# A change to a kernel

A Trainium2 kernel in raw Bass. Each change is traced through the code before it is run; then its result is given, and at the end why.

## The inputs

The reference program's inputs, by name, type and shape:

~~~text
x: float32 [2, 1024, 256]
ctx_1024: float32 [2, 64, 256]
L0_attn_W_in: float32 [256, 64]
L0_attn_b_in: float32 [64]
L0_attn_W_gate: float32 [256, 256]
L0_attn_b_gate: float32 [256]
L0_attn_W_out: float32 [256, 256]
L0_attn_b_out: float32 [256]
L0_attn_A: float32 [64, 64]
L0_attn_Bm: float32 [64, 64]
L0_attn_C: float32 [256, 64]
L0_attn_D: float32 [256, 64]
L0_xattn_Wq: float32 [256, 256]
L0_xattn_bq: float32 [256]
L0_xattn_Wk: float32 [256, 256]
L0_xattn_bk: float32 [256]
L0_xattn_Wv: float32 [256, 256]
L0_xattn_bv: float32 [256]
L0_xattn_Wo: float32 [256, 256]
L0_xattn_bo: float32 [256]
L0_ffn_Wr: float32 [256, 8]
L0_ffn_br: float32 [8]
L0_ffn_W_up: float32 [4, 256, 682]
L0_ffn_b_up: float32 [4, 682]
L0_ffn_W_down: float32 [8, 682, 256]
L0_ffn_b_down: float32 [8, 256]
~~~

## The kernel

This version passes the check below. Parts that the changes do not touch are left out, as marked.

~~~python
from contextlib import ExitStack
import concourse.bass as bass
from concourse import mybir
def decoder_block(
    nc, x, ctx, w_in, b_in, w_gate, b_gate, w_out, b_out, a_mat, b_mat, c_mat, d_mat,
    wq, bq, wk, bk, wv, bv, wo, bo, wr, br, w_up, b_up, w_down, b_down, out,
):
    F32, F32R, BF16 = mybir.dt.float32, mybir.dt.float32r, mybir.dt.bfloat16
    F16 = mybir.dt.float16
    I32, U32 = mybir.dt.int32, mybir.dt.uint32
    ALU, ACT, AX = mybir.AluOpType, mybir.ActivationFunctionType, mybir.AxisListType
    B, T, D = x.shape
    P = 128
    KC = D // P
    TOK = B * T
    L = 8
    CH = T // L
    NT = TOK // P
    NB = 4
    BLK = TOK // NB
    TPB = BLK // P
    NS = w_in.shape[1]
    SE = ctx.shape[1]
    DK = 16
    HD = D // DK
    PR = HD // 2
    E = wr.shape[1]
    TOP = TOK // E
# ... lines 29 to 31 left out
    FC = -(-F // P)
    FP = FC * P
    FR = F - (FC - 1) * P
    assert 3 * FR + 2 == P
    RW = D + E
# ... lines 37 to 39 left out
    HIGH_ROUNDS = 7
    KQ = 3 * 32
    PAIR = 2
# ... lines 43 to 49 stand in the diff
    SOFTMAX_AT = (slice(0, NT - TPB), slice(NT - TPB, NT))
    es = ExitStack()
    with es:
        def dram(name, shape):
            return nc.dram_tensor(name, shape, F32, kind="Internal").ap()
        routed = dram("routed_rows", (TOK, RW))
        summed = dram("summed_rows", (TOK, D))
        top = [16512]
        def place(name, shape, dt, at=None):
            size = 2 if dt in (BF16, F16) else 4
            for s in shape[1:]:
                size *= s
            size = -(-size // 32) * 32
            if at is None:
                at = top[0]
                top[0] += size
            assert at + size <= 229344, (name, at + size)
            t = nc.alloc_sbuf_tensor_at(name, shape, dt, offset=at)
            offset_of[name] = at
            end_of[name] = at + size
            return t
        offset_of, end_of = {}, {}
        ident = place("ident", [P, P], F32)
# ... lines 73 to 78 left out
        pidx = place("pidx", [P, 1], I32)
        pbits = place("pbits", [P, 8], I32)
        pf = place("pf", [P, 8], F32)
        col_i = place("col_i", [P, P], I32)
        col_f = place("col_f", [P, P], F32)
        colm_i = place("colm_i", [P, P], I32)
        col7_f = place("col7_f", [P, P], F32)
# ... lines 86 to 92 stand in the diff
        reset_g = place("reset_g", [P, E, NT], BF16)
        reset_e = place("reset_e", [P, E * B, NT // B], BF16)
        tok_i = place("tok_i", [P, NT], I32)
        junk_m = place("junk_m", [P, 1], F32)
        step_f = place("step_f", [P, NT], F32)
        chunk_start = place("chunk_start", [P, B], F32)
        col8_i = place("col8_i", [P, P], I32)
        digit_b = place("digit_b", [P, 16, PAIR], F16)
# ... lines 101 to 106 stand in the diff
        stack_sign = place("stack_sign", [P, 2], F32)
        stack_one = place("stack_one", [P, 2], F32)
        b_in_c = place("b_in_c", [P, 1], F32)
# ... lines 110 to 124 left out
        X = place("X", [P, NT, RW], F32)
# ... lines 126 to 192 left out
        idx = place("idx", [P, NT], I32)
        XG = place("XG", [P, NT, RW], F32)
        FTH = place("FTH", [P, 4, KC, TOP], F32R, offset_of["X"])
        FTL = place("FTL", [P, 4, KC, TOP], F32R, end_of["FTH"])
        MH = place("MH", [P, 4, FC, TOP], F32R)
        ML = place("ML", [P, 4, FC, TOP], F32R)
        OHH = place("OHH", [P, PAIRS, NT, 16, PAIR], F16, offset_of["MH"] + 2 * FC * TOP * 4)
        OHL = place("OHL", [P, PAIRS, NT, 16, PAIR], F16, end_of["OHH"])
        OHT = place("OHT", [P, PAIRS, NT, 16, PAIR], F16, end_of["OHL"])
        token_b = place("token_b", [P, NT, PR_ROWS], F16, offset_of["MH"] + FC * TOP * 4)
        assert end_of["OHT"] <= end_of["MH"]
        WUR = place("WUR", [P, 2, KC, FP], F32)
        WUH = place("WUH", [P, 2, KC, FP], F32R)
        WUL = place("WUL", [P, 2, KC, FP], F32R)
        WDR = place("WDR", [P, 2, FC, D], F32)
        WDH = place("WDH", [P, 3, FC, D], F32R)
        WDL = place("WDL", [P, 3, FC, D], F32R)
# ... lines 210 to 225 stand in the diff
        bits = place("bits", [P, 2, P], I32)
        HV = place("HV", [P, P], F32)
        LV = place("LV", [P, P], F32)
# ... lines 229 to 237 left out
        low_end = place("low_end", [P, 4], I32)
        thr_i = place("thr_i", [P, 1], I32)
# ... lines 240 to 245 left out
        cie = place("cie", [P, E * B, NT // B], BF16)
        cxg = place("cxg", [P, E, NT], BF16)
        cxe = place("cxe", [P, E, NT], BF16)
# ... lines 249 to 257 stand in the diff
        high_part = bank[7][:, 384:385].bitcast(I32)
        ident_e = bank[7][:, 392:392 + E]
        def sem(name):
            return es.enter_context(nc.semaphore(name))
# ... lines 262 to 404 left out
        def bank_of(name):
            return bank[turn_of[name][0]]
# ... lines 407 to 409 left out
        def wait_moved(eng, name):
            k, u = turn_of[name]
            eng.wait_ge(moved[k], u + 1)
        def wait_up_low(eng, g):
            eng.wait_ge(*((wu_lo_pool, 1) if g == 0 else (wu_lo_dve, g)))
        def wait_down_low(eng, e):
            eng.wait_ge(*((wd_lo, e + 1) if e < LOW_BY_DVE else (wd_lo_dve, e + 1 - LOW_BY_DVE)))
        def phase2_over(eng):
            wait_moved(eng, ("lgt", NB - 1))
        def sem_filled(name):
            return filled[turn_of[name][0]]
        def sem_moved(name):
            return moved[turn_of[name][0]]
# ... lines 423 to 453 left out
        ath_made = sem("ath_made")
        lm_made, ex_made, s2_made, routed_made = [
            sem(n) for n in ("lm_made", "ex_made", "s2_made", "routed_made")]
        routed_out, summed_out = sem("routed_out"), sem("summed_out")
        cand_made, cnt_act, rest_made = sem("cand_made"), sem("cnt_act"), sem("rest_made")
        cnt_made, rt_made, prefix_in, slots_made, onehot_made, lh_made = [
            sem(n) for n in ("cnt_made", "rt_made", "prefix_in", "slots_made", "onehot_made", "lh_made")]
        gathered = [sem(f"gathered{e}") for e in range(E)]
        first_rows_in = sem("first_rows_in")
        scattered = [sem(f"scattered{e}") for e in range(E)]
        wu_in, wd_in = [sem("wu_in0"), sem("wu_in1")], [sem("wd_in0"), sem("wd_in1")]
        wd_masked, wu_zero, stack_masks = sem("wd_masked"), sem("wu_zero"), sem("stack_masks")
        wu_hi, wu_lo_pool, wu_lo_dve = sem("wu_hi"), sem("wu_lo_pool"), sem("wu_lo_dve")
        wd_hi, wd_lo, wd_lo_dve = sem("wd_hi"), sem("wd_lo"), sem("wd_lo_dve")
        fth_made = sem("fth_made")
        mid_made, mh_made = sem("mid_made"), sem("mh_made")
# ... lines 470 to 476 stand in the diff
            def link(ins):
                count[0] += 1
                ins.then_inc(s, 1)
                eng.wait_ge(s, count[0])
# ... lines 481 to 485 left out
        def _(sp):
            xr = by_tiles(x.rearrange("b t d -> (b t) d"))
            for n in range(NB):
# ... lines 489 to 491 left out
                sp.dma_start(X[:, TPB * n:TPB * (n + 1), 0:D], xr[:, b, j0:j0 + TPB, :]).then_inc(x_in[n], 16)
# ... lines 493 to 495 left out
            with nc.allow_non_contiguous_dma(reason="short bias columns"):
# ... lines 497 to 504 left out
                sp.dma_start(bv_all[:], bv.rearrange("(a n) -> a n", a=1).to_broadcast([P, D])).then_inc(kv_in, 16)
# ... lines 506 to 552 left out
            def load_up(g):
# ... lines 554 to 557 left out
                sp.dma_start(WUR[:, g % 2, :, 0:F], wu).then_inc(wu_in[g % 2], 16)
# ... lines 559 to 578 left out
            for b in range(B):
                sp.dma_start(by_tiles(summed)[:, b], X[:, NT // B * b:NT // B * (b + 1), 0:D]).then_inc(summed_out, 16)
            sp.wait_ge(routed_made, 1)
            for b in range(B):
                sp.dma_start(by_tiles(routed)[:, b], X[:, NT // B * b:NT // B * (b + 1), :]).then_inc(routed_out, 16)
# ... lines 584 to 586 left out
                load_down(2 * g - 1)
                load_down(2 * g)
            load_down(E - 1)
# ... lines 590 to 596 stand in the diff
                by_act = LAST_GROUPS[LAST_BY_ACT][0]
                if 2 * q < by_act:
                    sp.wait_ge(ln3_out, 2 * q + 2)
                else:
                    sp.wait_ge(ln3_out_dve, 2 * q + 2 - by_act)
                sp.dma_start(os_[:, 2 * q:2 * q + 2, :], Y[:, 2 * q:2 * q + 2, :]).then_inc(y_out, 16)
# ... lines 603 to 606 left out
        def _(pool):
# ... lines 608 to 611 left out
            link(pool.memset(ident[:], 0.0))
            pool.affine_select(out=ident[:], in_=ident[:], compare_op=ALU.not_equal, fill=1.0,
                               base=0, pattern=[[-1, P]], channel_multiplier=1).then_inc(ident_made, 1)
            pool.wait_ge(ident_made, 1)
            link(pool.memset(mx_s[NS:P, 0:NS], 0.0))
            pool.tensor_copy(mx_s[NS:P, NS:P], ident[NS:P, NS:P]).then_inc(mx_made, 1)
# ... lines 618 to 646 left out
            for base in (0, -2):
                link(pool.affine_select(out=sel_s[:], in_=sel_s[:], compare_op=ALU.not_equal, fill=1.0, base=base,
                                        pattern=[[-4, PR], [-1, 2], [0, SE]], channel_multiplier=1))
# ... lines 650 to 670 left out
            for c in range(KC):
                wait_moved(pool, ("kt", c))
                for b in range(B):
                    pool.tensor_tensor(
                        KM[:, b, c], kt_s[:, c, b * SE:(b + 1) * SE].unsqueeze(1).to_broadcast([P, HD // KC, SE]),
                        mask_hi3[:].unsqueeze(2).to_broadcast([P, HD // KC, SE]), ALU.mult).then_inc(km_made, 1)
# ... lines 677 to 679 left out
            pool.tensor_tensor(kl_s[:], kf_s[:], kh_s[:].bitcast(F32), ALU.subtract).then_inc(kl_made, 1)
            pool.wait_ge(kl_made, 1)
            def scale(k, width=1, shifted=True):
# ... lines 683 to 688 left out
                if shifted:
                    pool.tensor_scalar(shift[:, k:k + 1], mean_var[:, k, 0:1], rstd[:, k:k + 1], -1.0,
                                       ALU.mult, ALU.mult).then_inc(ln_scale, 1)
            for g in UNITS:
# ... lines 693 to 702 left out
                if live(g, "z2"):
# ... lines 704 to 706 left out
                    if t < BY_POOL:
                        pool.tensor_scalar(X[:, t, 0:D], X[:, t, 0:D], mean_var[:, k, 0:1], rstd[:, k:k + 1],
                                           ALU.subtract, ALU.mult).then_inc(ln2_out, 1)
            phase2_over(pool)
            pool.memset(WUR[:, :, :, F + 2 * FR:FP], 0.0).then_inc(wu_zero, 1)
            def up_low(g):
                pool.wait_ge(wu_hi, g + 1)
                pool.tensor_tensor(WUL[:, g % 2], WUR[:, g % 2], WUH[:, g % 2].bitcast(F32), ALU.subtract)\
                    .then_inc(wu_lo_pool, 1)
            def down_low(e):
                pool.wait_ge(wd_hi, e + 1)
                if e >= 3:
                    wait_filled(pool, ("dn", e - 3, 1))
                last = WDR[:, e % 2, FC - 1]
                pool.tensor_scalar(last, last, stack_low[:, 1:2], None, ALU.mult).then_inc(wd_masked, 1)
                pool.tensor_tensor(WDL[:, e % 3, 0:FC - 1], WDR[:, e % 2, 0:FC - 1],
                                   WDH[:, e % 3, 0:FC - 1].bitcast(F32), ALU.subtract)
                pool.wait_ge(wd_masked, e + 1)
# ... lines 725 to 730 stand in the diff
            wait_moved(pool, ("idx", 0))
            pool.wait_ge(routed_out, 16 * B)
            pool.wait_ge(summed_out, 16 * B)
            for s in range(NT):
                if s % (2 * PAIR) == 0:
                    wait_moved(pool, ("idx", s // (2 * PAIR)))
# ... lines 737 to 743 stand in the diff
                for h in range(2):
                    wait_moved(pool, ("dn", e, h))
# ... lines 746 to 767 stand in the diff
            with nc.allow_non_contiguous_dma(reason="short bias columns"):
                act.wait_ge(win_zero, 1)
                act.dma_start(win_s[:, :, NS:P], w_in.rearrange("(c p) n -> p c n", p=P)).then_inc(win_in, 16)
# ... lines 771 to 774 left out
            def whole(w, src, arrived):
                act.wait_ge(arrived, 16)
                act.activation(w[0][:], src[:], ACT.Copy).then_inc(w_hi, 1)
            whole(WIN, win_s, win_in)
            def x_high(n):
                for c in range(KC):
                    wait_filled(act, ("xt", n, c))
                    act.activation(XH[:, n, c], bank_of(("xt", n, c))[:], ACT.Copy).then_inc(xh_made, 1)
            x_high(0)
            for n in range(NB):
# ... lines 785 to 789 left out
                act.activation(HU[NS:P, n * BLK:(n + 1) * BLK], bank_of(("u", n))[NS:P, :], ACT.Identity,
                               bias=b_in_c[NS:P, :]).then_inc(sem_moved(("u", n)), 1)
                m = POWERS[n]
                wait_filled(act, ("tw", m))
                act.activation(TW[:, n + 1, :], bank[5][0:NS, 0:NS], ACT.Copy).then_inc(moved[5], 1)
# ... lines 795 to 797 left out
            def gate_out(g):
                n, c = g // 2, g % 2
                wait_filled(act, ("gate", g))
                act.activation(G[:, n, c], bank_of(("gate", g))[:], ACT.Sigmoid,
                               bias=b_gate_c[:, c:c + 1]).then_inc(sem_moved(("gate", g)), 1)
            for i in range(L):
                if POWER_AT.get(i, 256) < 256:
                    m = POWER_AT[i]
                    wait_filled(act, ("tw", m))
                    act.activation(TW[:, 4 + i, :], bank[5][0:NS, 0:NS], ACT.Copy).then_inc(moved[5], 1)
                if i == 0:
                    act.wait_ge(bias1_in, 16 * 3)
                if i == 1:
                    wait_filled(act, "cd")
                    act.activation(cdt_s[:], bank[0][:, 0:D], ACT.Copy).then_inc(moved[0], 1)
                    wait_filled(act, "ctx")
                    for c in range(KC):
                        got = bank[1][:, c * P:(c + 1) * P].rearrange("p (b s) -> p b s", b=B)
                        last = act.activation(ctd_s[:, c], got.unsqueeze(2).to_broadcast([P, B, 2, SE]), ACT.Copy)
                    last.then_inc(moved[1], 1)
                if i == 4:
                    wait_filled(act, "w1")
                    act.activation(W1[:], bank[3][:, 0:D], ACT.Copy).then_inc(moved[3], 1)
# ... lines 821 to 825 left out
            for k in range(len(LEVELS)):
# ... lines 827 to 834 left out
                if k == 2:
                    wait_moved(act, ("kt", 0))
                    wait_moved(act, ("kt", 1))
                    got = kt_s[:].rearrange("p c (b s) -> p c b s", b=B)
# ... lines 839 to 841 left out
                if k == 3:
                    act.wait_ge(kf_made, 2)
                    act.activation(kh_s[:], kf_s[:], ACT.Copy).then_inc(kh_made, 1)
# ... lines 845 to 851 left out
            def exps(m, j):
# ... lines 853 to 861 left out
                act.activation(PT[m % 2][:, j, :], bank_of(("sc", m, j))[:], ACT.Exp, scale=SCALE)\
                    .then_inc(sem_moved(("sc", m, j)), 1)
# ... lines 864 to 866 left out
            for g in UNITS:
# ... lines 868 to 915 left out
                if n is not None:
# ... lines 917 to 919 left out
                    act.activation(LGT[:], bank_of(("lg", n))[:, 0:P], ACT.Copy).then_inc(sem_moved(("lg", n)), 1)
                if live(g, "x2t"):
# ... lines 922 to 925 left out
                    act.activation(X2T[:, t % TPB, :], bank_of(("x2t", t))[:, 0:D], ACT.Copy)\
                        .then_inc(sem_moved(("x2t", t)), 1)
# ... lines 928 to 932 left out
            act.activation(X[:, :, D:RW], S2[:], ACT.Copy).then_inc(routed_made, 1)
# ... lines 934 to 944 left out
            def up_high(g, part=None):
# ... lines 946 to 951 left out
                if part is None:
                    act.activation(WUH[:, g % 2], WUR[:, g % 2], ACT.Copy).then_inc(wu_hi, 1)
# ... lines 954 to 977 left out
            def middle_high(e, p):
# ... lines 979 to 990 left out
                if p < FPAIRS - 1:
                    act.activation(MH[:, e % 4, 2 * p:2 * p + 2], mid, ACT.Copy).then_inc(mh_made, 1)
# ... lines 993 to 996 left out
            for step in expert_steps:
                e = step[1]
                if step[0] == "gt":
                    if e == 0:
                        wait_filled(act, "first_rows")
                        act.activation(FTH[:, 0, :, 0:P], bank_of("first_rows")[:, 0:TOP].rearrange("p (c n) -> p c n", c=KC),
                                       ACT.Copy).then_inc(fth_made, 1)
# ... lines 1004 to 1006 left out
                    got = bank_of(step)[:, :].rearrange("p (c n) -> p c n", c=KC)
                    at = slice(P if e == 0 else 0, TOP)
                    act.activation(FTH[:, e % 4, :, at], got[:, :, at], ACT.Copy).then_inc(fth_made, 1)
# ... lines 1010 to 1014 left out
                        up_high(e // GS + 1)
            for h in range(2):
# ... lines 1017 to 1026 stand in the diff
        def _(pe):
            order = [0] * 8
            def turn(name):
                k, u = turn_of[name]
                assert order[k] == u, name
# ... lines 1032 to 1044 left out
            def keep_busy(b, n):
                for _ in range(n):
                    pe.matmul(bank[b][:, :], ones_b[:], ones_b[:].unsqueeze(1).to_broadcast([P, 4, P]),
                              start=True, stop=True)
# ... lines 1049 to 1063 left out
            def x_transposed(n):
                pe.wait_ge(x_in[n], 16)
                for c in range(KC):
# ... lines 1067 to 1069 left out
                    last.then_inc(sem_filled(("xt", n, c)), 1)
# ... lines 1071 to 1074 left out
            for n in range(NB):
                if n + 1 < NB:
                    x_transposed(n + 1)
                if n == 0:
                    pe.wait_ge(ab_in, 48)
                    o = turn("ab")
                    pe.transpose(o[0:NS, 0:P], ab_s[:, :], ident[:]).then_inc(filled[3], 1)
# ... lines 1082 to 1088 left out
                ]).then_inc(sem_filled(("u", n)), 1)
# ... lines 1090 to 1110 left out
            def gate_half(g, half):
# ... lines 1112 to 1117 left out
                if half == 1:
                    last.then_inc(sem_filled(("gate", g)), 1)
            for i in range(L):
# ... lines 1121 to 1123 left out
                pe.matmul(o[0:NS, 0:B * CH], ab_s[:], hu4[:, :, i, :], start=True, stop=True)\
                    .then_inc(sem_filled(("step", i)), 1)
# ... lines 1126 to 1259 left out
            def attention_out(t):
# ... lines 1261 to 1264 left out
                ]).then_inc(sem_filled(("z2", t)), 1)
            def x2_transposed(t):
# ... lines 1267 to 1270 left out
                last.then_inc(sem_filled(("x2t", t)), 1)
            def logits(n, parts):
# ... lines 1273 to 1281 left out
                if TPB - 1 in parts:
                    last.then_inc(sem_filled(("lg", n)), 1)
            def logits_transposed(n):
                o = turn(("lgt", n))
                wait_moved(pe, ("lg", n))
                pe.transpose(o[:, 0:P], LGT[:], ident[:]).then_inc(sem_filled(("lgt", n)), 1)
# ... lines 1288 to 1330 left out
            pe.transpose(o[:, 0:P], S2[:].rearrange("p t e -> p (t e)"), ident[:]).then_inc(filled[0], 1)
            pe.wait_ge(masks_made, 1)
            for r in range(ROUNDS):
# ... lines 1334 to 1336 left out
                pe.wait_ge(cnt_made, r + 1)
                pe.matmul(o[:, 0:3], same_expert[:], cnt[:, r, :], start=False, stop=True)\
                    .then_inc(sem_filled(("tot", r)), 1)
            pe.wait_ge(rt_made, 1)
            o = turn("thr")
            pe.matmul(o[:, 0:E], ones_f[:], rt[:], start=True, stop=True).then_inc(filled[3], 1)
            pe.wait_ge(prefix_in, 1)
# ... lines 1344 to 1354 left out
            pe.matmul(second, ones_b[:], first_rows.to_broadcast([P, E, NT // B]), start=False, stop=False)
            pe.matmul(o[:, 0:P], ones_b[:], rows_g, start=False, stop=True).then_inc(filled[5], 1)
            def slot_numbers(k):
                o = turn(("ids", k))
                pe.wait_ge(onehot_made, k + 1)
                for t in range(NT):
                    last = pe.matmul(o[0:PR_ROWS, 0:PR_ROWS], OHH[:, k, t].rearrange("p s e -> p (s e)"),
                                     OHT[:, k, t].rearrange("p s e -> p (s e)"), start=(t == 0), stop=(t == NT - 1))
                last.then_inc(sem_filled(("ids", k)), 1)
# ... lines 1364 to 1382 stand in the diff
                    pe.wait_ge(first_rows_in, 16)
                    for c in range(KC):
                        last = pe.transpose(o[:, c * P:(c + 1) * P], XG[:, 0, c * P:(c + 1) * P], ident[:])
                    last.then_inc(sem_filled("first_rows"), 1)
                o = turn(("gt", e))
                pe.wait_ge(gathered[e], 16 if e == 0 else 32)
                for c in range(KC):
                    for h in range(1 if e == 0 else 0, 2):
                        last = pe.transpose(o[:, (2 * c + h) * P:(2 * c + h + 1) * P],
                                            XG[:, 2 * e + h, c * P:(c + 1) * P], ident[:])
                last.then_inc(sem_filled(("gt", e)), 1)
            def up(e, p):
# ... lines 1395 to 1419 left out
                last.then_inc(sem_filled(("up", e, p)), 1)
            def down(e):
                pe.wait_ge(wd_hi, e + 1)
                wait_down_low(pe, e)
                for h, p in ((0, 0), (1, 0), (0, 1), (0, 2), (1, 1), (1, 2)):
                    o = turn(("dn", e, h)) if p == 0 else bank_of(("dn", e, h))
# ... lines 1426 to 1436 left out
            for kind, *at in expert_steps:
                {"gt": tokens, "up": up, "dn": down}[kind](*at)
                if (kind, *at) == ("up", 0, 0):
                    slot_numbers(PAIRS - 1)
# ... lines 1441 to 1455 stand in the diff
                    pe.matmul(o[:, at], ROWS[0][:, t], OUTH[:, 0], start=True, stop=False)
                    pe.matmul(o[:, at], ROWS[0][:, t], OUTL[:, 0], start=False, stop=False)
# ... lines 1458 to 1465 stand in the diff
            link = chain(dve, dve_step)
            def low(w, src, n):
                dve.wait_ge(w_hi, n)
                dve.tensor_tensor(w[1][:], src[:], w[0][:].bitcast(F32), ALU.subtract).then_inc(w_lo, 1)
            low(WIN, win_s, 1)
            def x_low(n):
                for c in range(KC):
                    dve.wait_ge(xh_made, KC * n + c + 1)
                    dve.tensor_tensor(XL[:, n, c], bank_of(("xt", n, c))[:], XH[:, n, c].bitcast(F32), ALU.subtract)\
                        .then_inc(sem_moved(("xt", n, c)), 1)
            def head_rows():
# ... lines 1477 to 1479 left out
                link(dve.tensor_copy(col_f[:], col_i[:]))
                link(dve.tensor_copy(pf[:, 0:2], pbits[:, 0:2]))
# ... lines 1482 to 1502 left out
            def masks(part):
                if part == 0:
# ... lines 1505 to 1509 left out
                    link(dve.tensor_copy(pf[:, 6:7], pidx[:]))
                if part == 1:
                    dve.tensor_copy(pf[:, 2:6], pbits[:, 2:6])
                    link(dve.tensor_copy(ident_b[:], ident[:]))
                if part == 3:
                    for b in range(B):
                        dve.tensor_scalar(chunk_start[:, b:b + 1], pf[:, 6:7], float(L), float(b * T), ALU.mult,
                                          ALU.add)
                    dve.tensor_scalar(pf[:, 1:2], pf[:, 3:4], 2.0, pf[:, 5:6], ALU.mult, ALU.add)
                    link(dve.tensor_copy(col7_f[:], colm_i[:]))
                if part == 2:
                    link(dve.tensor_copy(step_f[:], tok_i[:]))
                    for b in range(B):
                        at = slice(b * NT // B, (b + 1) * NT // B)
# ... lines 1524 to 1535 stand in the diff
                if part == 9:
                    dve.tensor_scalar(junk_m[:], col_f[:, 0:1], 0.0, None, ALU.mult).then_inc(masks_made, 1)
            def between_steps(i):
# ... lines 1539 to 1541 left out
            for i in range(L):
                name = ("step", i)
                wait_filled(dve, name)
                got = bank_of(name)[0:NS, 0:B * CH].rearrange("p (b c) -> p b c", b=B)
                dst = hu4[:, :, i + 1, :] if i + 1 < L else HS[:, :, 1:CH + 1]
                dve.tensor_copy(dst, got).then_inc(sem_moved(name), 1)
# ... lines 1548 to 1551 left out
            for k, d in enumerate(LEVELS):
# ... lines 1553 to 1558 left out
                dve.tensor_tensor(HS[:, :, 1 + d:CH + 1], HS[:, :, 1 + d:CH + 1],
                                  bank_of(name)[0:NS, 0:B * (CH - d)].rearrange("p (b c) -> p b c", b=B), ALU.add)\
                    .then_inc(sem_moved(name), 1)
                if k in V_AT:
# ... lines 1563 to 1566 left out
                    got, bias = [w.rearrange("p (j h d) -> p j h d", j=PR, h=2) for w in (bank[4 + b][:, 0:D], bv_all[:])]
# ... lines 1568 to 1573 left out
            for q in range(4):
# ... lines 1575 to 1578 left out
                got = bank_of(name)[0:NS, :].rearrange("p (i b c) -> p b i c", i=2, b=B)[:, :, i0:, :]
                dve.tensor_tensor(to, to, got, ALU.add).then_inc(sem_moved(name), 1)
            def gated(n):
                for c in range(KC):
                    wait_filled(dve, ("y", n, c))
                    wait_moved(dve, ("gate", 2 * n + c))
                    dve.tensor_tensor(G[:, n, c], bank_of(("y", n, c))[:], G[:, n, c], ALU.mult)\
                        .then_inc(sem_moved(("y", n, c)), 1)
            gated(0)
            gated(1)
            def add(which, t, name):
# ... lines 1590 to 1593 left out
                dve.tensor_tensor(r, bank_of(name)[:, 0:D], r, ALU.add).then_inc(sem_moved(name), 1)
            def statistics(which, t, name):
                wait_moved(dve, name)
                k = norm_at[which, t]
                dve.bn_stats(bn6[:, k, :], X[:, t, 0:D]).then_inc(ln_stats, 1)
# ... lines 1599 to 1602 left out
            def maxima(t, c):
# ... lines 1604 to 1606 left out
                dve.tensor_reduce(NMF[:, t % 2, c * half:(c + 1) * half],
                                  bank_of(name)[:].rearrange("p (h k) -> p h k", k=SE), AX.X, ALU.max,
                                  negate=True).then_inc(sem_moved(name), 1)
# ... lines 1610 to 1623 left out
            def biased(n):
# ... lines 1625 to 1627 left out
                got = bank_of(("lgt", n))[:, 0:P].rearrange("p (s e) -> p s e", s=TPB)[:, :, 0:E]
                dve.tensor_tensor(lgt[:, TPB * n:TPB * n + TPB, :], got,
                                  br_all[:].unsqueeze(1).to_broadcast([P, TPB, E]), ALU.add)\
                    .then_inc(sem_moved(("lgt", n)), 1)
# ... lines 1632 to 1733 left out
            for r in range(ROUNDS):
# ... lines 1735 to 1739 left out
                last.then_inc(cnt_made, 1)
# ... lines 1741 to 1752 left out
                dve.tensor_scalar(junk_n[:], bank_of(name)[:, 0:3], TOP - 0.5, 0.0, ALU.is_ge, ALU.add,
                                  accum_out=over[:, r:r + 1]).then_inc(sem_moved(name), 1)
# ... lines 1755 to 1766 left out
            dve.tensor_scalar(rt[:], ident_e, thr_i[:].bitcast(F32), None, ALU.mult)\
                .then_inc(rt_made, 1)
# ... lines 1769 to 1779 left out
            dve.tensor_tensor(flat(cxe), flat(cie), flat(eq), ALU.subtract).then_inc(prefix_in, 1)
            dve.tensor_scalar(sl[2][:], ge[:], -4096.0, 4096.0, ALU.mult, ALU.add)
            wait_filled(dve, "pg")
            dve.tensor_tensor(flat(sl[0]), bank[4][:, 0:P], flat(gt), ALU.mult).then_inc(moved[4], 1)
            wait_filled(dve, "pe")
            dve.tensor_tensor(flat(sl[1]), bank[5][:, 0:P], flat(eq), ALU.mult).then_inc(moved[5], 1)
# ... lines 1786 to 1790 left out
            dve.tensor_copy(sl_f[:], sl_i[:, 1:3].rearrange("p k e t -> p k t e")).then_inc(slots_made, 1)
            dve.wait_ge(slots_made, 1)
            shape = [P, NT, 16, PAIR]
            def one_hot(out, digit, k):
                return dve.tensor_tensor(
                    out[:, k], sl_f[:, digit, :, PAIR * k:PAIR * (k + 1)].unsqueeze(2).to_broadcast(shape),
                    digit_b[:].unsqueeze(1).to_broadcast(shape), ALU.is_equal)
# ... lines 1798 to 1800 left out
            def numbered(k):
                dve.wait_ge(low_digit, k + 1)
                if k == 0:
                    dve.wait_ge(step_made, 1)
                dve.tensor_tensor(OHT[:, k].rearrange("p t s e -> p (t s e)"), OHL[:, k].rearrange("p t s e -> p (t s e)"),
                                  token_b[:].rearrange("p t s -> p (t s)"), ALU.mult).then_inc(onehot_made, 1)
# ... lines 1807 to 1820 stand in the diff
                    .then_inc(sem_moved(("idx", k)), 1)
            digits(0)
            numbered(0)
            digits(1)
# ... lines 1825 to 1834 stand in the diff
            def experts_out(e):
                for h in range(2):
                    s = 2 * e + h
# ... lines 1838 to 1840 left out
                    dve.tensor_scalar(OUT[:, s % 4, :], bank[3 + h][:, 0:D], XG[:, s, D + e:D + e + 1], None,
                                      ALU.mult).then_inc(moved[3 + h], 1)
            def middle_low(e, p):
                o = bank_of(("up", e, p))
                mid = o[:, :].rearrange("p (f n) -> p f n", f=2)
                dve.wait_ge(mh_made, FPAIRS * e + p + 1)
                if p < FPAIRS - 1:
                    fs = slice(2 * p, 2 * p + 2)
                    dve.tensor_tensor(ML[:, e % 4, fs], mid, MH[:, e % 4, fs].bitcast(F32), ALU.subtract)\
                        .then_inc(sem_moved(("up", e, p)), 1)
                else:
                    dve.tensor_tensor(ML[:, e % 4, FC - 2], mid[:, 0], MH[:, e % 4, FC - 2].bitcast(F32), ALU.subtract)
                    dve.scalar_tensor_tensor(ML[:, e % 4, FC - 1], mid[:, 1], stack_low[:, 0:1],
                                             MH[:, e % 4, FC - 1].bitcast(F32), ALU.mult, ALU.add)\
                        .then_inc(sem_moved(("up", e, p)), 1)
            def down_low(e):
                dve.wait_ge(wd_hi, e + 1)
                dve.tensor_tensor(WDL[:, e % 3, 0:FC - 1], WDR[:, e % 2, 0:FC - 1],
                                  WDH[:, e % 3, 0:FC - 1].bitcast(F32), ALU.subtract)
                dve.scalar_tensor_tensor(WDL[:, e % 3, FC - 1], WDR[:, e % 2, FC - 1], stack_low[:, 1:2],
                                         WDH[:, e % 3, FC - 1].bitcast(F32), ALU.mult, ALU.add)\
                    .then_inc(wd_lo_dve, 1)
            for step in expert_steps:
                e = step[1]
                if step[0] == "gt":
                    got = bank_of(step)[:, :].rearrange("p (c n) -> p c n", c=KC)
                    if e == 0:
                        dve.wait_ge(fth_made, 1)
                        dve.tensor_tensor(FTL[:, 0, :, 0:P], bank_of("first_rows")[:, 0:TOP].rearrange("p (c n) -> p c n", c=KC),
                                          FTH[:, 0, :, 0:P].bitcast(F32), ALU.subtract).then_inc(sem_moved("first_rows"), 1)
                    dve.wait_ge(fth_made, e + 2)
                    at = slice(P if e == 0 else 0, TOP)
                    dve.tensor_tensor(FTL[:, e % 4, :, at], got[:, :, at], FTH[:, e % 4, :, at].bitcast(F32),
                                      ALU.subtract).then_inc(sem_moved(step), 1)
# ... lines 1875 to 1878 left out
                if step[0] == "up":
# ... lines 1880 to 1884 left out
                    if step[2] == 2 and e % GS == 0 and e // GS + 1 < NG:
                        g = e // GS + 1
                        dve.wait_ge(wu_hi, g + 1)
                        dve.tensor_tensor(WUL[:, g % 2], WUR[:, g % 2], WUH[:, g % 2].bitcast(F32),
                                          ALU.subtract).then_inc(wu_lo_dve, 1)
                    if step[2] == 2 and e in (E - 3, E - 2):
                        h = e - (E - 3)
                        dve.wait_ge(rows_ready, 2)
# ... lines 1893 to 1897 left out
            for h in range(2):
                dve.wait_ge(outh_made, h + 1)
                dve.scalar_tensor_tensor(OUTL[:, h], bank[3 + h][:, 0:D], XG[:, NT - 2 + h, D + E - 1:D + E],
                                         OUTH[:, h].bitcast(F32), ALU.mult, ALU.subtract).then_inc(moved[3 + h], 1)
            def last_sum(q):
                if q < BY_PE:
                    dve.wait_ge(y_in[q], 16)
                    wait_filled(dve, ("sum", q))
                    r = Y[:, 2 * q:2 * q + 2, :].rearrange("p t d -> p (t d)")
                    dve.tensor_tensor(r, bank_of(("sum", q))[:], r, ALU.add).then_inc(sem_moved(("sum", q)), 1)
# ... lines 1908 to 1921 left out
            def last_shift(group):
# ... lines 1923 to 1925 left out
                dve.scalar_tensor_tensor(shift[:, at].unsqueeze(2), mean_var[:, at, 0:1], -1.0,
                                         rstd[:, at].unsqueeze(2), ALU.mult, ALU.mult).then_inc(ln3_shift, 1)
# ... lines 1928 to 1962 left out
~~~

## The check

Each version is built for the chip and then run in the instruction-level simulator with its race detector on. The run must end, and the outputs must be finite and agree with the reference within bounds. A version can fail by a data race, a semaphore race, a deadlock, NaN or inf, wrong values, a read of memory that it has not written, or a refusal by the build. The simulator fills memory that was never written with NaN and refuses most reads of bytes that still belong to an earlier tile. The race detector takes semaphore waits and drains, with what follows from them, as order. Queue order serves between TensorE's matmuls and transposes, except in the row-tile case below; on another engine it does not order a compute instruction's write after an earlier compute instruction's read, whatever the distance. It also counts as data races, when nothing orders them, two engines on one PSUM bank and 32-partition quadrant, reads included; two matmuls from different row tiles of one tiling mode into one bank and quadrant; and two Pool instructions in which different Q7 cores both read or both write the same 16 partitions, the cores being counted from each operand's start partition. A wait on an engine's compute instruction covers its earlier compute instructions. Most reads of SBUF or PSUM bytes last written under another tensor's name are refused, padding included.

## Change 1, to the kernel above

~~~diff
--- before.py
+++ after.py
@@ -43,7 +43,7 @@
     PAIRS = E // PAIR
     PR_ROWS = 16 * PAIR
     LAG = {"z1": -5, "mx": 2, "nmt": 6, "sc": 7, "pv": 11, "att": 12, "z2": 13, "x2t": 15, "lg": 16}
-    LOW_BY_DVE = 5
+    LOW_BY_DVE = 2
     BY_POOL = 8
     UNITS = range(LAG["z1"], NT + LAG["lg"] + 1)
     LEVELS = [1 << k for k in range(7)]
@@ -86,7 +86,7 @@
         half_mask = place("half_mask", [P, 2], F32)
         mask_hi3 = place("mask_hi3", [P, 8], F32)
         mask_lo3 = place("mask_lo3", [P, 8], F32)
-        mask_4 = place("mask_4", [P, 4], F32)
+        mask_4 = place("mask_4", [P, 4], F16)
         steps = place("steps", [P, ROUNDS, 8], F32)
         first = place("first", [P, 2, 4], F32)
         low_count = place("low_count", [P, 3], BF16)
@@ -101,6 +101,7 @@
         token_f = place("token_f", [P, NT], F32)
         warm = place("warm", [P, 1], F32)
         mask_own = place("mask_own", [P, PAIR], F32)
+        mask_place = place("mask_place", [P, 8, PAIR], F32)
         edge = place("edge", [P, 4], F32)
         row_f = place("row_f", [P, 1], F32)
         stack_low = place("stack_low", [P, 2], F32)
@@ -210,16 +211,12 @@
         OUT = place("OUT", [P, 4, D], F32)
         Y = place("Y", [P, NT, D], F32)
         ROWS = [place("ROWS0", [P, TOK], F32R, offset_of["WUR"]), place("ROWS1", [P, TOK], F32R)]
-        row_id = place("row_id", [P, TOK], I32, offset_of["ROWS1"])
+        row_id = place("row_id", [P, TOK], I32, offset_of["Y"])
         own_row = place("own_row", [P, 2], F32)
-        ident_r = place("ident_r", [P, P], F32R)
         OUTH = place("OUTH", [P, 2, D], F32R, end_of["ROWS0"])
         OUTL = place("OUTL", [P, 2, D], F32R, end_of["OUTH"])
-        BY_PE = 5
-        UNITS_BY_PE = NT // 2 - BY_PE
-        YH = place("YH", [P, UNITS_BY_PE, 2 * D], F32R, offset_of["WUH"])
-        YL = place("YL", [P, UNITS_BY_PE, 2 * D], F32R, offset_of["WUL"])
-        assert end_of["OUTL"] <= end_of["WUR"] and end_of["YH"] <= offset_of["WUH"] + 4 * KC * FP
+        BY_PE = 4
+        assert end_of["OUTL"] <= end_of["WUR"]
         LAST_GROUPS = ((0, 4), (4, 4), (8, 4), (12, 2), (14, 2))
         LAST_BY_ACT = 3
         top[0] = offset_of["ML"]
@@ -249,9 +246,7 @@
         sl = [place(f"sl{k}", [P, E, NT], F32) for k in range(5)]
         sl_i = place("sl_i", [P, 3, E, NT], I32)
         sl_f = place("sl_f", [P, 2, NT, E], F16)
-        ym = place("ym", [PR_ROWS, PAIRS, 16, PAIR], F32)
-        lk = place("lk", [PR_ROWS, PAIRS, 16], F32)
-        lh = place("lh", [PR_ROWS, PAIRS, 8, 16], F32)
+        lh = place("lh", [PR_ROWS, PAIRS, PAIR, 8, 16], F16)
         assert top[0] <= end_of["ML"]
         bank = [es.enter_context(nc.psum_tensor(f"bank{k}", [P, 512], F32)) for k in range(8)]
         step_table = bank[7][:, 256:256 + 8 * ROUNDS].rearrange("p (r j) -> p r j", j=8)
@@ -470,7 +465,7 @@
         y_in = [sem(f"y_in{q}") for q in range(NT // 2)]
         y_out = sem("y_out")
         rows_ready, rows_made = sem("rows_ready"), sem("rows_made")
-        outh_made, yh_made, yl_made = sem("outh_made"), sem("yh_made"), sem("yl_made")
+        outh_made = sem("outh_made")
         dve_step, act_step, pool_step = sem("dve_step"), sem("act_step"), sem("pool_step")
         def chain(eng, s):
             count = [0]
@@ -590,7 +585,7 @@
             for e in range(E - 1):
                 sp.wait_ge(scattered[e], 32)
             ys = summed.rearrange("(p i) d -> p i d", p=P)
-            for q in (0, 1, 5, 2, 6, 3, 7, 4):
+            for q in (0, 1, 4, 2, 5, 3, 6, 7):
                 sp.dma_start(Y[:, 2 * q:2 * q + 2, :], ys[:, 2 * q:2 * q + 2, :]).then_inc(y_in[q], 16)
             os_ = out.rearrange("b t d -> (b t) d").rearrange("(p i) d -> p i d", p=P)
             for q in range(NT // 2):
@@ -725,6 +720,7 @@
                 pool.tensor_tensor(WDL[:, e % 3, FC - 1], last, WDH[:, e % 3, FC - 1].bitcast(F32), ALU.add)\
                     .then_inc(wd_lo, 1)
             pool.wait_ge(stack_masks, 1)
+            pool.iota(row_id[:], pattern=[[1, NT], [NT, P]], base=0, channel_multiplier=0).then_inc(rows_ready, 1)
             up_low(0)
             down_low(0)
             down_low(1)
@@ -737,7 +733,7 @@
                 pool.indirect_dma_start(
                     XG[:, s, :], None, routed,
                     bass.IndirectOffsetOnAxis(ap=idx[:, s:s + 1].bitcast(U32), axis=0)).then_inc(gathered[s // 2] if s else first_rows_in, 16)
-            down_low(2)
+            pool.tensor_copy(own_row[:], idx[:, NT - 2:NT]).then_inc(rows_ready, 1)
             for e in range(E - 1):
                 if e:
                     pool.wait_ge(scattered[e - 1], 32)
@@ -746,22 +742,8 @@
                     pool.indirect_dma_start(
                         summed, bass.IndirectOffsetOnAxis(ap=idx[:, 2 * e + h:2 * e + h + 1].bitcast(U32), axis=0),
                         OUT[:, (2 * e + h) % 4, :], None, compute_op=ALU.add).then_inc(scattered[e], 16)
-                if e + 3 < LOW_BY_DVE:
-                    down_low(e + 3)
-                if e == 2:
-                    pool.iota(row_id[:], pattern=[[1, NT], [NT, P]], base=0, channel_multiplier=0).then_inc(rows_ready, 1)
-                    pool.tensor_copy(own_row[:], idx[:, NT - 2:NT]).then_inc(rows_ready, 1)
-                    pool.tensor_copy(ident_r[:], ident[:]).then_inc(rows_ready, 1)
-            def lower_half(q):
-                pool.wait_ge(yh_made, q + 1)
-                pool.tensor_tensor(YL[:, q], Y[:, 2 * (BY_PE + q):2 * (BY_PE + q) + 2, :].rearrange("p t d -> p (t d)"),
-                                   YH[:, q].bitcast(F32), ALU.subtract).then_inc(yl_made, 1)
-            lower_half(0)
-            lower_half(1)
             for t, count in LAST_GROUPS:
                 scale(2 * NT + t, count, shifted=False)
-                if t == 0:
-                    lower_half(2)
         @block.scalar
         def _(act):
             link = chain(act, act_step)
@@ -1017,10 +999,6 @@
                 wait_filled(act, ("dn", E - 1, h))
                 act.activation(OUTH[:, h], bank[3 + h][:, 0:D], ACT.Copy, scale=XG[:, NT - 2 + h, D + E - 1:D + E])\
                     .then_inc(outh_made, 1)
-            for q in range(UNITS_BY_PE):
-                act.wait_ge(y_in[BY_PE + q], 16)
-                act.activation(YH[:, q], Y[:, 2 * (BY_PE + q):2 * (BY_PE + q) + 2, :].rearrange("p t d -> p (t d)"),
-                               ACT.Copy).then_inc(yh_made, 1)
             for t in range(LAST_GROUPS[LAST_BY_ACT][0]):
                 normalise(3, t)
         @block.tensor
@@ -1364,19 +1342,20 @@
             def row_numbers(k):
                 pe.wait_ge(lh_made, k + 1)
                 o = turn(("idx", k))
-                pe.matmul(o[:, 0:2 * PAIR], lh[:, k].rearrange("p a l -> p (a l)"), mask_4[0:PR_ROWS, :],
-                          start=True, stop=True).then_inc(sem_filled(("idx", k)), 1)
+                for i in range(PAIR):
+                    last = pe.matmul(o[:, 0:2 * PAIR], lh[:, k, i].rearrange("p a l -> p (a l)"), mask_4[0:PR_ROWS, :],
+                                     start=(i == 0), stop=(i == PAIR - 1))
+                last.then_inc(sem_filled(("idx", k)), 1)
             slot_numbers(0)
             row_numbers(0)
             slot_numbers(1)
             wait_moved(pe, "st")
-            keep_busy(0, 3)
+            keep_busy(0, 2)
             row_numbers(1)
             keep_busy(0, 2)
             slot_numbers(2)
             keep_busy(0, 2)
             row_numbers(2)
-            keep_busy(0, 4)
             def tokens(e):
                 if e == 0:
                     o = turn("first_rows")
@@ -1441,15 +1420,11 @@
                 if (kind, *at) == ("up", 0, 1):
                     row_numbers(PAIRS - 1)
             pe.wait_ge(rows_made, 2)
-            pe.wait_ge(rows_ready, 3)
             for h in range(2):
                 pe.wait_ge(outh_made, h + 1)
                 wait_moved(pe, ("dn", E - 1, h))
             for q in range(NT // 2):
                 o = turn(("sum", q))
-                if q >= BY_PE:
-                    pe.wait_ge(yh_made, q - BY_PE + 1)
-                    pe.wait_ge(yl_made, q - BY_PE + 1)
                 for i in range(2):
                     at = slice(i * D, (i + 1) * D)
                     t = slice((2 * q + i) * P, (2 * q + i + 1) * P)
@@ -1458,8 +1433,9 @@
                     pe.matmul(o[:, at], ROWS[1][:, t], OUTH[:, 1], start=False, stop=False)
                     last = pe.matmul(o[:, at], ROWS[1][:, t], OUTL[:, 1], start=False, stop=(q < BY_PE))
                     if q >= BY_PE:
-                        pe.matmul(o[:, at], ident_r[:], YH[:, q - BY_PE, at], start=False, stop=False)
-                        last = pe.matmul(o[:, at], ident_r[:], YL[:, q - BY_PE, at], start=False, stop=True)
+                        if i == 0:
+                            pe.wait_ge(y_in[q], 16)
+                        last = pe.matmul(o[:, at], ident[:], Y[:, 2 * q + i, :], start=False, stop=True)
                 last.then_inc(sem_filled(("sum", q)), 1)
         @block.vector
         def _(dve):
@@ -1524,12 +1500,15 @@
                         dve.tensor_scalar(token_f[:, at], step_f[:, at], chunk_start[:, b:b + 1], None, ALU.add)
                 if part == 4:
                     dve.tensor_copy(digit_b[:], col8_i[:, 0:PR_ROWS].rearrange("p (s e) -> p s e", e=PAIR))
-                    dve.tensor_scalar(mask_own[:], col_f[:, 0:PAIR], pf[:, 3:4], None, ALU.is_equal)
+                    link(dve.tensor_scalar(mask_own[:], col_f[:, 0:PAIR], pf[:, 3:4], None, ALU.is_equal))
                     dve.tensor_scalar(same_expert[:], col7_f[:], pf[:, 2:3], None, ALU.is_equal)
                     dve.tensor_scalar(before_b[:], col_f[:], pf[:, 6:7], None, ALU.is_gt)
                 if part == 5:
                     dve.tensor_scalar(mask_lo3[:], col_f[:, 0:8], pf[:, 4:5], None, ALU.is_equal)
                     dve.tensor_scalar(mask_4[:], col_f[:, 0:4], pf[:, 1:2], None, ALU.is_equal)
+                    for i in range(PAIR):
+                        dve.tensor_scalar(mask_place[:, :, i], col_f[:, 0:8], pf[:, 4:5], mask_own[:, i:i + 1],
+                                          ALU.is_equal, ALU.mult)
                 if part >= 6:
                     a, b, sh = ((1, 2, 2), (2, 4, 4), (4, 8, 8), (8, ROUNDS, 16))[part - 6]
                     link(dve.tensor_scalar(steps[:, a:b, :], steps[:, 0:b - a, :], 2.0 ** -sh, None, ALU.mult))
@@ -1807,14 +1786,12 @@
             def by_slot(k):
                 rows = slice(0, PR_ROWS)
                 wait_filled(dve, ("ids", k))
-                dve.tensor_tensor(ym[:, k], bank_of(("ids", k))[rows, 0:PR_ROWS].rearrange("p (s e) -> p s e", e=PAIR),
-                                  mask_own[rows].unsqueeze(1).to_broadcast([PR_ROWS, 16, PAIR]), ALU.mult)\
-                    .then_inc(sem_moved(("ids", k)), 1)
-                wait_moved(dve, ("ids", k))
-                link(dve.tensor_reduce(lk[:, k], ym[:, k], AX.X, ALU.add))
-                dve.tensor_tensor(lh[:, k], lk[:, k].unsqueeze(1).to_broadcast([PR_ROWS, 8, 16]),
-                                  mask_lo3[rows].unsqueeze(2).to_broadcast([PR_ROWS, 8, 16]), ALU.mult)\
-                    .then_inc(lh_made, 1)
+                got = bank_of(("ids", k))[rows, 0:PR_ROWS].rearrange("p (l e) -> p e l", e=PAIR)
+                for i in range(PAIR):
+                    last = dve.tensor_tensor(lh[:, k, i], got[:, i].unsqueeze(1).to_broadcast([PR_ROWS, 8, 16]),
+                                             mask_place[rows, :, i].unsqueeze(2).to_broadcast([PR_ROWS, 8, 16]),
+                                             ALU.mult)
+                last.then_inc(lh_made, 1)
             def by_row(k):
                 wait_filled(dve, ("idx", k))
                 dve.tensor_copy(idx[:, 2 * PAIR * k:2 * PAIR * (k + 1)], bank_of(("idx", k))[:, 0:2 * PAIR])\
@@ -1825,10 +1802,10 @@
             by_slot(0)
             numbered(1)
             by_row(0)
+            by_slot(1)
             digits(2)
-            by_slot(1)
+            by_row(1)
             numbered(2)
-            by_row(1)
             by_slot(2)
             by_row(2)
             dve.wait_ge(stack_masks, 1)
~~~

### Trace

1. The hunks, in order.
- `LOW_BY_DVE` 5→2.
- `mask_4` becomes F16.
- `mask_place [P, 8, PAIR]` F32 is added.
- `row_id` moves onto `Y`; `ident_r`, `YH`, `YL` go; `BY_PE` is 4.
- `ym` and `lk` go; `lh` becomes F16 `[PR_ROWS, PAIRS, PAIR, 8, 16]`.
- `yh_made`, `yl_made` go.
- SP's `Y` load order changes.
- Pool: the `row_id` iota moves to the start, `own_row` moves after the gathers, and `down_low(2)`, the later `down_low` calls and `lower_half` go.
- ACT: the `YH` copies go.
- PE: `row_numbers` uses two matmuls, `keep_busy` counts change, the `rows_ready` 3 wait goes, and `sum` q≥4 adds `Y` through `ident`.
- DVE: `mask_place` is built, `by_slot` is rewritten, and the by_slot/by_row order changes.

2. Sizes. The names `slice(i*D, ...)` in a 512-column bank and `OUT ... 4` fit D = 256. T·B with `LAST_GROUPS` ending at 16 gives NT = 16 and TOK = 2048. `NT - 2 + h` being expert E-1's slots gives E = 8, so PAIRS = 4 and PR_ROWS = 32. `mask_place` adds 64 bytes. `mask_4` stays at 32 bytes after rounding (16→32; 8→32). `ident_r` frees 512 bytes. `lh` is 4·2·8·16·2 = 2048 bytes, as before (4·8·16·4 = 2048), and `ym` and `lk` free space under the `ML` assert. Space shrinks overall.

3. `row_id` on `Y`: 8192 bytes inside 16384. Is the iota's data overwritten by a `Y` load before it is used? SP loads `Y` only after `sp.wait_ge(scattered[e], 32)` for e = 0..6. DVE builds the rows in steps `step[2] == 2 and e in (E - 3, E - 2)`, behind `rows_ready` 2, before its output for expert 6, which feeds the last scatter. The exact reads are left out, but DVE order and the scatter chain place them earlier than the load. `rows_ready` now gets exactly two increments, from the iota and the `own_row` copy; PE's wait for 3 is removed, so no count is left short there.

4. `LOW_BY_DVE = 2`: Pool runs `down_low(0)` and `down_low(1)`, giving `wd_lo` = 2. For e = 2 the wait helper gives `wd_lo_dve` ≥ 1, and e = 7 gives 6. The DVE call site is left out; with the constant as its bound it makes six calls. The printed lines do not contradict that.

5. `mask_place` reads `mask_own` (part 4) and `pf[:, 4:5]`. The `link(...)` now on `mask_own` makes DVE wait for it, so the same-engine read-after-write is ordered, as the Trainium skill's VectorE page requires. The scalars are `[P, 1]` F32 both, legal.

6. The new product. `got[p, e', l]` times `mask_place[p, a, i]` yields `lh[p, i, a, l]`, nonzero only where i equals the row's expert digit. Summing two matmuls over i replaces the reduce over e'. Token numbers up to 2047 and 0/1 masks are exact in F16; M = 128, K = 32, N = 4. Both operands are F16. `start` on i = 0 and `stop` on i = 1 form one group. Values hold. DVE takes one PSUM input and one SBUF input, and writes SBUF; legal.

7. The waits and increments of `by_slot`. The removed block held
`.then_inc(sem_moved(("ids", k)), 1)` and `wait_moved(dve, ("ids", k))`.
The new block ends with `last.then_inc(lh_made, 1)` only. Is `moved` for the bank of `("ids", k)` raised elsewhere? In the printed lines PE's `slot_numbers` raises `sem_filled(("ids", k))`, and `by_row` raises `sem_moved(("idx", k))`, one per idx tenant. No added line raises it for ids. Unchanged lines cannot supply it, since the old version would then have counted twice.

8. The meaning of the missing counts. `turn_of[name]` gives bank k and tenant number u, and `wait_moved` is `eng.wait_ge(moved[k], u + 1)`. PE's `slot_numbers` still calls `turn(("ids", k))`, with `assert order[k] == u`, so ids still occupies a tenant number. The table is in an unchanged part. Every tenant on that bank after an ids thus has a `moved` value one lower than its number assumes, and one more for each further ids there.

9. Trip k = 0. PE fills ids 0; DVE reads it and raises `lh_made` to 1; `row_numbers(0)` passes `pe.wait_ge(lh_made, 1)`. Suppose ids 0 is tenant u of bank b: `moved[b]` stays at u. If idx 0 lies on b, Pool's `wait_moved(pool, ("idx", 0))` needs u + 2 and gets u + 1 at most. If ids 1 or a later ids lies on b, its turn needs the emptying of ids 0. If neither, a later tenant of b (`first_rows`, `gt`, `up`, `dn`, `sum`) is stuck: for example `wait_moved(pool, ("dn", e, h))` or `wait_moved(pe, ("dn", E - 1, h))`.

10. Could ids be the last tenants of their banks? The four ids come at the start of the expert stage, before most expert tenants and the 8 `sum` tenants, which go through `turn`. The bank numbers and the body of `turn` after its assert are left out. For nothing to hang, all four would need banks no one waits on afterwards; with eight banks, of which 3 and 4 serve `dn` and others serve gt, up and sum, that is improbable.

11. `lh_made` does order PE after DVE's read of ids for each k, so the data of bank b is safe; it does not alter the `moved` count. The shortage is therefore one of progress.

12. Remaining places. DVE's new order: `by_slot(1)` waits for ids 1, whose one-hot comes from `numbered(1)`, issued earlier. `by_row(1)` waits for idx 1, which PE issues before `slot_numbers(2)`, so moving it before `numbered(2)` makes no cycle. In `sum`, q = 4..7 waits `y_in[q]` before reading `Y` with F32 `ident` and F32 `Y`, both F32; `ident.T @ Y` adds `Y` into the open group, with `start=False`. SP loads all eight q once.

13. Weighing. The one strong fault is the lost `moved` increment of ids: the semaphore falls short on every schedule, and the first waiter for a later tenant of that bank never proceeds. The forecast is a deadlock, in the slot-number and gather stage or at a later tenant of the bank. The residual doubt is only in the unseen bank table and `turn`.

Verdict before the run: it deadlocks (chance of passing: 6 in 100).

### Result

The version deadlocked.

~~~text
DeadlockException: Deadlock detected!
simulate(): machine quiescent with 29 timeline(s) still parked — deadlock:
  core 0 I-1365: parked on SemWait { wait: SyncWait { sync_type: semaphore, id: 103, ant_name: Some("filled3"), wait_mode: sem_ge_imm, wait_value: Some(27), wait_reg: None }, receive_overhead_ns: 8 }
  core 0 I-2899: parked on SemWait { wait: SyncWait { sync_type: semaphore, id: 111, ant_name: Some("moved3"), wait_mode: sem_ge_imm, wait_value: Some(26), wait_reg: None }, receive_overhead_ns: 12 }
  core 0 I-387: parked on SemWait { wait: SyncWait { sync_type: semaphore, id: 221, ant_name: Some("wd_lo_dve"), wait_mode: sem_ge_imm, wait_value: Some(1), wait_reg: None }, receive_overhead_ns: 0 }
[cut]
~~~

## Trying a fix

Steps 7 to 9 found it: `by_slot` no longer raises `sem_moved(("ids", k))`. The parked `moved3` wait for 26 and `filled3` wait for 27 are likely that shortage; `wd_lo_dve` at 1 is likely downstream. The list is cut. The last product must free the bank.

~~~diff
--- before.py
+++ after.py
@@ -1341,5 +1341,5 @@
                 last.then_inc(sem_filled(("ids", k)), 1)
             def row_numbers(k):
-                pe.wait_ge(lh_made, k + 1)
+                wait_moved(pe, ("ids", k))
                 o = turn(("idx", k))
                 for i in range(PAIR):
@@ -1792,5 +1792,5 @@
                                              mask_place[rows, :, i].unsqueeze(2).to_broadcast([PR_ROWS, 8, 16]),
                                              ALU.mult)
-                last.then_inc(lh_made, 1)
+                last.then_inc(sem_moved(("ids", k)), 1)
             def by_row(k):
                 wait_filled(dve, ("idx", k))
~~~

The second product now raises the bank's count once per ids tenant, after both reads of the bank, and PE's wait on it also covers both writes of `lh`. One increment per instruction is kept. The new risk is a left-out waiter on `lh_made`, which is unlikely. The larger doubt is a second fault hidden so far: the left-out call site of the vector engine's `down_low` may not reach expert 2. On balance a pass is likely. Chance of passing: 80 in 100.

The patched version passed the check.

The run confirms that the missing `moved` count of the `ids` tenants was the fault, and that it hid no second one; the patched version was not run on a chip. The patch cures it and gives up no part of the change. The doubt about the left-out call site of `down_low` was a guess, and the pass removes it. `lh_made` is still created, but no printed line uses it now; it can go if no left-out line names it.

## Why change 1 failed

The rule is in the code: each tenant of a PSUM bank that a later tenant of that bank follows has to raise `moved` once, since `wait_moved` is `eng.wait_ge(moved[k], u + 1)` with u the tenant's number. Before change 1 the multiply into `ym` supplied that count for `ids`, and `lh_made` only ordered the data. On a chip (not run) the same wait could never be met; the Trainium skill's page on debugging hangs lists unsatisfiable semaphore waits as a cause.

The trace in hindsight. The forecast was right, by the right cause. Step 7 decided it. Step 10 called a harmless placement "improbable" as a guess over the unprinted bank table; the result and the pass of the patched version settle that doubt. Step 9 could only list possible first waiters, and the cut message leaves the waiting engines and tenant names open. Step 4's call site and part of step 3's order rested on left-out lines; the patched version passes with both as they are. The trace named no second fault, and none showed.

To carry over. When a rewrite removes or merges the instruction that reads a numbered PSUM tenant, check that the new last reader, or an instruction ordered after all the reads, still raises that tenant's `moved` count once. Another semaphore that orders the data does not replace it.
